# A change to a kernel

A Trainium2 kernel in raw Bass. Each change is traced through the code before it is run; then its result is given, and at the end why.

## The inputs

From the reference program:

~~~python
kernel_name = 'mk_adj_preln_d1_adj_r2_b2a7dd'
_drawn_inputs = setup_inputs
def setup_inputs(seed: int=0):
    np.random.seed(seed)
    _w = jnp.asarray
    def _rec_inputs():
        import jax
        import jax.numpy as jnp
        _gk = jax.random.key(seed)
        x = 7.22e-05 + 1 * jax.random.normal(jax.random.fold_in(_gk, 1), (4096, 512), jnp.float32)
        _a = jax.random.bernoulli(jax.random.fold_in(_gk, 2), 0.00195312, (4096, 4096))
        _a = jnp.logical_or(_a, jnp.swapaxes(_a, -1, -2))
        _a = jnp.logical_or(_a, jnp.eye(4096, dtype=bool))
        _af = _a.astype(jnp.float32)
        adj = _af
        return (x, adj)
    x, adj = _rec_inputs()
    def _L0_gnn_setup():
        import jax, jax.numpy as jnp
        import numpy as np
        N = 4096
        D = 512
        key = jax.random.key(seed)
        ks = jax.random.split(key, 13)
        w_scale = 1.0 / np.sqrt(D)
        inp = {'query': jax.random.normal(ks[0], (N, D), dtype=jnp.float32), 'key': jax.random.normal(ks[1], (N, D), dtype=jnp.float32), 'value': jax.random.normal(ks[2], (N, D), dtype=jnp.float32), 'adj_matrix': jax.random.randint(ks[3], (N, N), 0, 2).astype(jnp.float32), 'Wq': jax.random.normal(ks[4], (D, D), dtype=jnp.float32) * w_scale, 'bq': jax.random.normal(ks[5], (D,), dtype=jnp.float32) * 0.01, 'Wk': jax.random.normal(ks[6], (D, D), dtype=jnp.float32) * w_scale, 'bk': jax.random.normal(ks[7], (D,), dtype=jnp.float32) * 0.01, 'Wv': jax.random.normal(ks[8], (D, D), dtype=jnp.float32) * w_scale, 'bv': jax.random.normal(ks[9], (D,), dtype=jnp.float32) * 0.01, 'Wm': jax.random.normal(ks[10], (D, D), dtype=jnp.float32) * w_scale, 'bm': jax.random.normal(ks[11], (D,), dtype=jnp.float32) * 0.01}
        return inp
    _L0_gnn_all = _L0_gnn_setup()
    _L0_gnn_in = {k: v for k, v in _L0_gnn_all.items() if k in ('key', 'value', 'Wq', 'bq', 'Wk', 'bk', 'Wv', 'bv', 'Wm', 'bm')}
    del _L0_gnn_all
    return {'x': x, 'adj': adj, 'L0_gnn_key': _L0_gnn_in['key'], 'L0_gnn_value': _L0_gnn_in['value'], 'L0_gnn_Wq': _L0_gnn_in['Wq'], 'L0_gnn_bq': _L0_gnn_in['bq'], 'L0_gnn_Wk': _L0_gnn_in['Wk'], 'L0_gnn_bk': _L0_gnn_in['bk'], 'L0_gnn_Wv': _L0_gnn_in['Wv'], 'L0_gnn_bv': _L0_gnn_in['bv'], 'L0_gnn_Wm': _L0_gnn_in['Wm'], 'L0_gnn_bm': _L0_gnn_in['bm']}
def setup_inputs(seed=0):
    import zlib
    import numpy as np
    out = dict(_drawn_inputs(seed))
    spreads = {}
    factors = {'L0_gnn_bq': 64.0, 'L0_gnn_bk': 64.0, 'L0_gnn_bv': 6.089, 'L0_gnn_bm': 5.69}
    for name, (base, spread) in spreads.items():
        noise = np.random.default_rng([zlib.crc32(name.encode()), seed]).standard_normal(out[name].shape)
        drawn = base * np.exp(spread * noise) if base else spread * noise
        out[name] = jnp.asarray(drawn.astype(out[name].dtype))
    for name, factor in factors.items():
        out[name] = (out[name] * factor).astype(out[name].dtype)
    return out
~~~

## The kernel

This version passes the check below. Parts that the changes do not touch are left out, as marked.

~~~python
import concourse.bass as bass
from concourse import mybir
from contextlib import ExitStack
def adjacency_attention(nc, x, adj, key, value, Wq, bq, Wk, bk, Wv, bv, Wm, bm, out):
    fp32 = mybir.dt.float32
    fp16 = mybir.dt.float16
    bf16 = mybir.dt.bfloat16
    i32 = mybir.dt.int32
    ALU = mybir.AluOpType
    ACT = mybir.ActivationFunctionType
    X = mybir.AxisListType.X
    ABSMAX = bass.bass_isa.ReduceOp.absmax
    P = 128
    N, D = x.shape
    M = key.shape[0]
    ND = D // P
    CW = 512
    CM = CW // P
    NC = M // CW
    NB = N // P
# ... lines 21 to 26 stand in the diff
    ADJ_SLOTS = 4
    EPS = 1e-5
    ROOT = float(N) ** 0.5
    TOP = 8192.0
    PSCALE = 16384.0
    EXPONENT = 0x7F800000
    assert ROOT == 64.0 and NC == 8 and N % (2 * P) == 0 and M % CW == 0 and D == 4 * P
    ctx = ExitStack()
    with ctx:
        def sb(name, shape, dt=fp32):
            return ctx.enter_context(nc.sbuf_tensor(name, shape, dt))
        def sem(name):
            return ctx.enter_context(nc.semaphore(name))
        Kbuf = sb("Kbuf", [P, NC * 2048])
        Vbuf = sb("Vbuf", [P, M // P * D])
        Zbuf = sb("Zbuf", [P, 2, NC * CW])
        adjb = sb("adjb", [P, ADJ_SLOTS, CW])
# ... lines 44 to 58 stand in the diff
        wcol = sb("wcol", [P, ND + 1])
        wpair = sb("wpair", [P, ND, 2], fp16)
        ksum = sb("ksum", [P, NC])
        vsum = sb("vsum", [P, NC + 2])
        wmax = sb("wmax", [P, 2, 4])
        ast, bst, wst = sb("ast", [P, 7]), sb("bst", [P, 7]), sb("wst", [P, 7])
# ... lines 65 to 69 left out
        mhalf, half = sb("mhalf", [P, 1]), sb("half", [P, 1])
        hscale = sb("hscale", [P, 1])
        eps = sb("eps", [P, 1])
        qst = sb("qst", [P, 6])
        rs = sb("rs", [P, 2, 4])
        unit = sb("unit", [P, 2])
# ... lines 76 to 82 stand in the diff
        T = [bank("T0"), bank("T1")]
        O = [bank("O0"), bank("O1")]
        M0, M1 = bank("M0"), bank("M1")
        z0, z1 = Zbuf[:, 0, :], Zbuf[:, 1, :]
        def weight(z, at):
            return z[:, at:at + ND * D].rearrange("p (k d) -> p k d", k=ND)
        Wq_sb, Wk_sb = weight(z0, 0), weight(z0, ND * D)
# ... lines 90 to 96 stand in the diff
        FILLS = ["A"] * ND + ["Wm^T"] * ND + ["B"] * (ND - 1) + [0] * ND + ["B", "bias"]
        for g in range(1, NC):
            FILLS += [g] * ND
        FIRST_KEYS = 2
        def read_by_act(n):
            return FILLS[n] == "Wm^T"
# ... lines 103 to 109 left out
        def k_stage(g):
            at = Kbuf[:, (g + 1) * 2048:(g + 2) * 2048] if g < NC - 1 else z1[:, 2048:4096]
            return at.rearrange("p (j d) -> p j d", j=CM)
        def k_pair(g, half, s):
            at = (g * 2 + half) * ND * CW + s * CW
            return Kbuf[:, :].bitcast(fp16)[:, at:at + CW]
        V_PARTS = [(g * CM, CM) for g in range(NC - 1)] + [(M // P - 4, 2), (M // P - 2, 1), (M // P - 1, 1)]
        def v_stage(j, n=1):
            if j >= M // P - 2:
                return (xr, osb)[j - (M // P - 2)][:, :]
            return Vbuf[:, (j + 2) * D:(j + 2 + n) * D]
# ... lines 121 to 126 stand in the diff
        m_in, wv_in, bm_in = sem("m_in"), sem("wv_in"), sem("bm_in")
        b_in = sem("b_in")
        k_in = [sem(f"k_in{g}") for g in range(NC)]
        v_in = [sem(f"v_in{g}") for g in range(len(V_PARTS))]
        x_in = sem("x_in")
        x2_in = sem("x2_in")
        adj_in = [sem(f"adj_in{s}") for s in range(ADJ_SLOTS)]
        stored = sem("stored")
        ident_ready = sem("ident_ready")
# ... lines 136 to 156 left out
        v_root = sem("v_root")
        ounit_ready = sem("ounit_ready")
        v_hi = sem("v_hi")
        v_ready = sem("v_ready")
        bn_ready = sem("bn_ready")
        stats_ready = sem("stats_ready")
# ... lines 163 to 170 stand in the diff
        qp_done = sem("qp_done")
# ... lines 172 to 178 stand in the diff
        abs_ready = sem("abs_ready")
        drop_ready = sem("drop_ready")
        cmax_ready = sem("cmax_ready")
        rowmax_ready = sem("rowmax_ready")
        smax_ready = sem("smax_ready")
        exp_done = sem("exp_done")
# ... lines 185 to 193 stand in the diff
        xr_ready = sem("xr_ready")
        res_ready = sem("res_ready")
        Q_SMALL = 10
        def wait(eng, s, v):
            if not (isinstance(v, int) and v <= 0):
                eng.wait_ge(s, v)
        class Step:
            def __init__(self, i, j):
                self.t, self.j, self.c, self.p = PASS * i + j, j, j % NC, (j // NC) % 2
                self.b = 2 * i + j // NC
                fixed = isinstance(i, int)
                t, b = (self.t, self.b) if fixed else (PASS + j, 2 + j // NC)
# ... lines 206 to 211 stand in the diff
                self.has_exp = b >= 1 and (not late or b - 1 < NB)
# ... lines 213 to 219 stand in the diff
        def run(engine, step):
            for i in range(FIRST):
                for j in range(PASS):
                    step(Step(i, j))
            with engine.Fori(FIRST, NPASS - 1) as i:
                for j in range(PASS):
                    step(Step(i, j))
            for j in range(PASS):
# ... lines 228 to 232 left out
        def _(sp):
            def load_adj(b, c, slot):
                sp.dma_start(adjb[:, slot, :], adj[bass.ds(b * P, P), c * CW:(c + 1) * CW])\
                    .then_inc(adj_in[slot], 16)
            kv = key.rearrange("(g j p) d -> g p j d", p=P, j=CM)
# ... lines 238 to 242 left out
            sp.dma_start(xq[:, :], x[0:P, :]).then_inc(x_in, 16)
            sp.dma_start(Wm_sb, Wm.rearrange("(k p) d -> p k d", p=P)).then_inc(m_in, 16)
            sp.dma_start(Wv_sb, Wv.rearrange("(p k) d -> p k d", k=ND)).then_inc(wv_in, 16)
            for g in range(NC):
# ... lines 247 to 255 left out
            sp.dma_start(xq[:, :], x[P:2 * P, :]).then_inc(x_in, 16)
            def step(s):
                if s.has_scores and s.more_adj:
                    wait(sp, z1_ready, s.t + 1)
                    load_adj(s.b + (s.c + ADJ_SLOTS) // NC, (s.c + ADJ_SLOTS) % NC, s.j % ADJ_SLOTS)
                if s.c == 0 and s.has_out:
# ... lines 262 to 264 left out
                if s.c == 6 and s.more_x:
                    wait(sp, qTp_done, s.b + 2)
                    sp.dma_start(xq[:, :], x[bass.ds((s.b + 2) * P, P), :]).then_inc(x_in, 16)
                if s.c == 7 and s.has_out:
# ... lines 269 to 276 left out
        def _(pool):
            pool.memset(mhalf[:, :], -0.5)
            pool.memset(half[:, :], 0.5)
            pool.memset(hscale[:, :], HS)
            pool.memset(eps[:, :], EPS)
            pool.memset(ident[:, :], 0.0).then_inc(ident_ready, 1)
# ... lines 283 to 288 stand in the diff
                wait(pool, var_ready, n)
                nc.gpsimd.tensor_tensor(rstd[:, 1:2], rstd[:, 0:1], mhalf[:, :], ALU.pow).then_inc(root_ready, 1)
                wait(pool, root_ready, n)
                nc.gpsimd.tensor_tensor(rstd[:, 2:3], rstd[:, 1:2], hscale[:, :], ALU.mult).then_inc(rstd_ready, 1)
            rstd_of(1)
            def over_rows(dst, src, ready, done):
# ... lines 295 to 302 left out
            def step(s):
                if s.c == 0 and s.has_prep:
# ... lines 305 to 309 left out
                if s.c == 2 and s.has_out:
                    wait(pool, x2_in, 16 * (s.b - 1))
                    nc.gpsimd.tensor_tensor(xr[:, :], xr[:, :], obias[:, :], ALU.add).then_inc(xr_ready, 1)
            run(pool, step)
        @block.tensor
        def _(pe):
            def split_product(ps, lhs, rhs, start, stop):
                nc.tensor.matmul(ps, lhs[0], rhs[0], start=start, stop=False)
# ... lines 318 to 343 stand in the diff
                if fill >= len(START):
                    by_act = read_by_act(fill - len(START))
                    pe.wait_ge(start_act if by_act else start_dve, reads(fill - len(START), by_act))
                return START[fill % len(START)]
            def filled(last):
                nonlocal fill
                last.then_inc(start_mm, 1)
                fill += 1
            for k in range(ND):
                pe.wait_ge(w_in[k], 32)
                for s in range(ND):
                    last = nc.tensor.matmul(START[s][:, :], Wq_sb[:, k, s * P:(s + 1) * P], Wk_sb[:, k, :],
                                            start=(k == 0), stop=(k == ND - 1))
                    if k == ND - 1:
                        filled(last)
            pe.wait_ge(reps_ready, 1)
            for k in range(ND):
                last = nc.tensor.matmul(S[0][:, :], bqrep[:, k, :], Wk_sb[:, k, :], start=(k == 0), stop=(k == ND - 1))
            last.then_inc(aside_mm, 1)
            for s in range(ND + 1):
                for k in range(ND):
# ... lines 365 to 371 stand in the diff
            for k in range(ND):
                ps = bank_of_next()
                for s in range(ND):
                    last = nc.tensor.transpose(blk(ps, s), wmv[:, s, k, :], ident[:, :])
                filled(last)
            pe.wait_ge(start_dve, ND)
# ... lines 378 to 380 left out
            def product_b(s):
# ... lines 382 to 384 left out
                for k in range(ND):
                    last = nc.tensor.matmul(ps[:, :], Wv_sb[:, k, s * P:(s + 1) * P], WmT[:, k, :],
                                            start=(k == 0), stop=(k == ND - 1))
                filled(last)
            def transpose_key(g):
                pe.wait_ge(k_in[g], 16)
                for s in range(ND):
                    ps = bank_of_next()
                    for m in range(CM):
                        last = nc.tensor.transpose(blk(ps, m), k_stage(g)[:, m, s * P:(s + 1) * P], ident[:, :])
                    filled(last)
            for s in range(ND - 1):
                product_b(s)
            transpose_key(0)
            product_b(ND - 1)
            ps = bank_of_next()
# ... lines 401 to 407 stand in the diff
                if s.has_scores:
                    if s.c == 0:
                        wait(pe, q_ready, s.b + 1)
                    if isinstance(s.t, int) and s.t < NC:
                        pe.wait_ge(start_dve, reads(last_fill(s.t), False))
                    if isinstance(s.t, int) and s.t == 0:
# ... lines 414 to 443 stand in the diff
                if s.c == 2 and s.has_prep:
                    transpose_x(s.b + 2)
                if s.c == 3 and s.has_prep:
# ... lines 447 to 465 stand in the diff
        @block.scalar
        def _(act):
            act.dma_start(bqc[:, :], bq.rearrange("(p k) -> p k", k=ND)).then_inc(b_in, 16)
# ... lines 469 to 481 stand in the diff
                act.wait_ge(start_mm, fill + 1)
                nc.scalar.activation(dst, START[fill % len(START)][:, :], ACT.Copy, scale=scale).then_inc(start_hi, 1)
                fill += 1
            def key_high(g):
                for s in range(ND):
                    high_of(k_pair(g, 0, s), kst[:, 4:5])
            def square_key(g):
                act.wait_ge(k_in[g], 16)
                if g > 0:
                    act.wait_ge(k_sum, g)
# ... lines 492 to 497 stand in the diff
            act.wait_ge(aside_mm, 1)
            nc.scalar.activation(qbias[:, :], S[0][:, :], ACT.Copy).then_inc(aside_read, 1)
# ... lines 500 to 506 stand in the diff
                fill += 1
            for g in range(1, NC - ND + 1):
                square_key(g)
            act.wait_ge(b_small, 5)
            for s in range(ND - 1):
                high_of(B_sb[:, 0, s, :], bst[:, 4:5])
# ... lines 513 to 521 stand in the diff
                j, m = V_PARTS[g]
# ... lines 523 to 529 stand in the diff
                    act.wait_ge(v_small, 5)
                if j >= 2:
# ... lines 532 to 552 stand in the diff
                        wait(act, smax_ready, 2 * s.b)
# ... lines 554 to 571 stand in the diff
            def row_stats(n):
                wait(dve, x_in, 16 * n)
                nc.vector.bn_stats(bn[:, :], xq[:, :]).then_inc(bn_ready, 1)
            def mean_var():
                nc.vector.bn_aggr(mv[:, :], bn[:, :]).then_inc(stats_ready, 1)
            def normalise(n):
                wait(dve, rstd_ready, n)
                nc.vector.tensor_scalar(xq[:, :], xq[:, :], mv[:, 0:1], rstd[:, 2:3], ALU.subtract, ALU.mult)\
                    .then_inc(xn_ready, 1)
            def row_scales(n, p):
                first = Q_SMALL * (n - 1)
                wait(dve, qp_done, n)
                nc.vector.scalar_tensor_tensor(out=xq[:, :], in0=M1[:, :], scalar=ast[:, 5:6], in1=qbias[:, :],
                                               op0=ALU.mult, op1=ALU.add).then_inc(q_small, 1)
                wait(dve, q_small, first + 1)
                nc.vector.tensor_reduce(qst[:, 0:1], xq[:, :], X, ALU.max, apply_absolute_value=True).then_inc(q_small, 1)
                nc.vector.tensor_reduce(qst[:, 4:5], M0[:, 0:2], X, ALU.add).then_inc(q_small, 1)
                wait(dve, q_small, first + 2)
                nc.vector.tensor_scalar_max(qst[:, 1:2], qst[:, 0:1], 2.0 ** -20).then_inc(q_small, 1)
                wait(dve, q_small, first + 3)
                nc.vector.tensor_scalar(qst[:, 5:6], qst[:, 4:5], wst[:, 5:6], wcol[:, ND:ND + 1],
                                        ALU.mult, ALU.add).then_inc(q_small, 1)
                wait(dve, q_small, first + 4)
                nc.vector.tensor_scalar(qst[:, 2:3].bitcast(i32), qst[:, 1:2].bitcast(i32), EXPONENT, None,
                                        ALU.bitwise_and).then_inc(q_small, 1)
                wait(dve, q_small, first + 6)
                nc.vector.reciprocal(qst[:, 3:4], qst[:, 2:3]).then_inc(q_small, 1)
                nc.vector.tensor_scalar(unit[:, p:p + 1], qst[:, 2:3], kunit, None, ALU.mult).then_inc(q_small, 1)
                wait(dve, q_small, first + 7)
                nc.vector.tensor_scalar(rs[:, p, 0:1], qst[:, 3:4], kper, None, ALU.mult).then_inc(q_small, 1)
                wait(dve, q_small, first + 9)
# ... lines 603 to 622 stand in the diff
            dve.wait_ge(ident_ready, 2)
            for k in range(ND):
                nc.vector.tensor_scalar(bqrep[:, k, :], ident[:, :], 0.0, bqc[:, k:k + 1], ALU.mult, ALU.add)
                last = nc.vector.tensor_scalar(bvrep[:, k, :], ident[:, :], 0.0, bvc[:, k:k + 1], ALU.mult, ALU.add)
            last.then_inc(reps_ready, 1)
            row_stats(1)
# ... lines 629 to 634 stand in the diff
                nc.vector.tensor_scalar(st[:, 2:3].bitcast(i32), st[:, 0:1].bitcast(i32), EXPONENT, None,
                                        ALU.bitwise_and).then_inc(chain, 1)
                dve.wait_ge(chain, 3)
                nc.vector.reciprocal(st[:, 3:4], st[:, 2:3]).then_inc(chain, 1)
                nc.vector.tensor_scalar(st[:, 5:6], st[:, 2:3], unit_of, None, ALU.mult)
                dve.wait_ge(chain, 4)
                nc.vector.tensor_scalar(st[:, 4:5], st[:, 3:4], top, None, ALU.mult)
                nc.vector.tensor_scalar(st[:, 6:7], st[:, 3:4], 1.0 / unit_of, None, ALU.mult).then_inc(chain, 1)
            fill = 0
            def low_of(high, low, scale):
                nonlocal fill
                dve.wait_ge(start_hi, sum(f not in ("Wm^T", "bias") for f in FILLS[:fill + 1]))
                nc.vector.scalar_tensor_tensor(out=low, in0=START[fill % len(START)][:, :], scalar=scale, in1=high,
                                               op0=ALU.mult, op1=ALU.subtract).then_inc(start_dve, 1)
                fill += 1
            def largest(at, weights):
                for n, w in enumerate(weights):
                    last = nc.vector.tensor_reduce(wmax[:, 0, at + n:at + n + 1], w.rearrange("p k d -> p (k d)"), X,
                                                   ALU.max, apply_absolute_value=True)
                last.then_inc(wmax_ready, 1)
            def scale_of_product(st, chain, at, n, unit_of):
                dve.wait_ge(wmax_all, n)
                nc.vector.tensor_tensor(st[:, 1:2], wmax[:, 1, at:at + 1], wmax[:, 1, at + 1:at + 2], ALU.mult)\
                    .then_inc(chain, 1)
                dve.wait_ge(chain, 1)
                scale_of(st, chain, 2.0 ** -40, 2 * TOP / D, unit_of)
# ... lines 661 to 663 left out
            scale_of_product(ast, a_small, 0, 1, D / (2 * TOP) / HS)
            for s in range(ND):
                low_of(A_sb[:, 0, s, :], A_sb[:, 1, s, :], ast[:, 4:5])
            dve.wait_ge(aside_read, 2)
            nc.vector.tensor_reduce(wst[:, 0:1], wcol[:, 0:ND], X, ALU.max, apply_absolute_value=True).then_inc(w_small, 1)
            dve.wait_ge(w_all, 1)
            scale_of(wst, w_small, 2.0 ** -40, TOP, 1.0 / (TOP * HS))
            dve.wait_ge(w_small, 5)
            nc.vector.tensor_scalar(wpair[:, :, 0], wcol[:, 0:ND], wst[:, 4:5], None, ALU.mult).then_inc(w_hi, 1)
# ... lines 673 to 679 stand in the diff
            scale_of_product(bst, b_small, 2, 2, D / (2 * TOP))
            fill += ND
            def key_low(g):
                for s in range(ND):
                    low_of(k_pair(g, 0, s), k_pair(g, 1, s), kscale)
            for s in range(ND - 1):
                low_of(B_sb[:, 0, s, :], B_sb[:, 1, s, :], bst[:, 4:5])
            dve.wait_ge(k_sum, NC)
            nc.vector.tensor_reduce(kst[:, 0:1], ksum[:, :], X, ALU.max).then_inc(k_small, 1)
            dve.wait_ge(k_all, 1)
            scale_of(kst, k_small, 2.0 ** -40, TOP, 1.0 / (TOP * TOP * ROOT))
# ... lines 691 to 702 stand in the diff
                dve.wait_ge(v_hi, j + 1)
                nc.vector.scalar_tensor_tensor(out=v_pair(j, 1), in0=v_stage(j), scalar=vscale,
                                               in1=v_pair(j, 0), op0=ALU.mult, op1=ALU.subtract).then_inc(v_ready, 1)
# ... lines 706 to 711 stand in the diff
                    if s.c == 0:
                        wait(dve, q_small, Q_SMALL * (s.b + 1))
                        if s.has_prep:
# ... lines 715 to 721 stand in the diff
                        .then_inc(z1_ready, 1)
                if s.c == 0 and s.has_prep:
                    mean_var()
                if s.has_max:
                    if not s.has_scores:
                        wait(dve, drop_ready, s.t)
                    q, c = (s.j - 1) // NC % 2, (s.j - 1) % NC
                    last = Zbuf[:, q, c * CW:(c + 1) * CW]
                    nc.vector.tensor_tensor_reduce(out=last, in0=drop[:, :], in1=last, scale=1.0, scalar=-3.4e38,
                                                   op0=ALU.add, op1=ALU.max, accum_out=cmx[:, q, c:c + 1])\
                        .then_inc(cmax_ready, 1)
                    if s.c == 0:
                        wait(dve, cmax_ready, s.t)
                        nc.vector.tensor_reduce(smx[:, q, 0:1], cmx[:, q, :], X, ALU.max).then_inc(rowmax_ready, 1)
                        wait(dve, exp_done, NPAIR * (s.b - 2))
                        nc.vector.tensor_copy(smx[:, q, 2:3], unit[:, q:q + 1]).then_inc(smax_ready, 1)
# ... lines 738 to 750 stand in the diff
                    for j in range((s.t - V_FIRST) * CM, (s.t - V_FIRST + 1) * CM):
                        value_low(j)
                if s.has_scores:
                    wait(dve, abs_ready, s.t + 1)
                    nc.vector.tensor_scalar(drop[:, :], drop[:, :], rs[:, r, 1:2], rs[:, r, 2:3], ALU.is_lt, ALU.mult)\
                        .then_inc(drop_ready, 1)
                if isinstance(s.t, int):
                    if s.t == V_FIRST - 1:
# ... lines 759 to 761 left out
                        scale_of(vst, v_small, 2.0 ** -40, 2 * TOP, 1.0 / (2 * TOP))
                        dve.wait_ge(v_small, 5)
                        nc.vector.tensor_tensor(ounit[:, :], vst[:, 5:6], bst[:, 5:6], ALU.mult).then_inc(ounit_ready, 1)
                if s.c == 1 and s.has_prep:
                    normalise(s.b + 2)
                if s.c == 1 and s.has_out:
# ... lines 768 to 788 stand in the diff
                    if isinstance(s.t, int):
                        dve.wait_ge(ounit_ready, 1)
                    nc.vector.scalar_tensor_tensor(out=xr[:, :], in0=M1[:, :], scalar=ounit[:, :], in1=xr[:, :],
                                                   op0=ALU.mult, op1=ALU.add).then_inc(res_ready, 1)
            run(dve, step)
# ... lines 794 to 813 left out
~~~

## The check

Each version is built for the chip and then run in the instruction-level simulator with its race detector on. The run must end, and the outputs must be finite and agree with the reference within bounds. A version can fail by a data race, a semaphore race, a deadlock, NaN or inf, wrong values, a read of memory that it has not written, or a refusal by the build. The simulator fills memory that was never written with NaN and refuses most reads of bytes that still belong to an earlier tile.

## Change 1, to the kernel above

~~~diff
--- before.py
+++ after.py
@@ -21,6 +21,7 @@
     STEPS = NB * NC
     PASS = 2 * NC
     NPASS = STEPS // PASS
+    LAG_P = 8
     LAG_T = 9
     LAG_V = 10
     NPAIR = NC // 2
@@ -44,15 +45,16 @@
         A_sb = sb("A_sb", [P, 2, ND, D], fp16)
         B_sb = sb("B_sb", [P, 2, ND, D], fp16)
         xq = sb("xq", [P, D])
-        ho = sb("ho", [P, 2, ND, P], fp16)
+        ho = sb("ho", [P, 2, D], fp16)
         osb = sb("osb", [P, D])
         xr = sb("xr", [P, D])
-        qT = sb("qT", [P, 2, 2, ND, P], fp16)
-        pT = sb("pT", [P, 2, 2, CM, P], fp16)
+        qT = sb("qT", [P, 2, 2, D], fp16)
+        pT = sb("pT", [P, 2, 2, CW], fp16)
         drop = sb("drop", [P, CW])
         qbias = sb("qbias", [P, D])
         obias = sb("obias", [P, D])
         ident = sb("ident", [P, P])
+        ident16 = sb("ident16", [P, P], fp16)
         bqc = sb("bqc", [P, ND])
         bkc = sb("bkc", [P, ND])
         bvc = sb("bvc", [P, ND])
@@ -76,7 +78,7 @@
         cmx = sb("cmx", [P, 2, NC])
         smx = sb("smx", [P, 2, 3])
         psums = sb("psums", [P, 2, NPAIR])
-        rsum = sb("rsum", [P, 2])
+        rsum = sb("rsum", [P, 3])
         def bank(name):
             return ctx.enter_context(nc.psum_tensor(name, [P, 512], fp32))
         S = [bank("S0"), bank("S1")]
@@ -90,7 +92,7 @@
         Wv_sb = weight(z1, 0)
         Wm_sb = weight(B_sb[:, :, :, :].rearrange("p a k d -> p (a k d)").bitcast(fp32), 0)
         WmT = weight(z0, ND * D)
-        bqrep = pT[:, :, :, :, :].rearrange("p a b m n -> p (a b m n)").bitcast(fp32)[:, 0:ND * P]\
+        bqrep = pT[:, :, :, :].rearrange("p a b n -> p (a b n)").bitcast(fp32)[:, 0:ND * P]\
             .rearrange("p (k n) -> p k n", k=ND)
         bvrep = osb[:, :].rearrange("p (k n) -> p k n", k=ND)
         START = [T[0], T[1], O[0], O[1]]
@@ -121,6 +123,14 @@
         def v_pair(j, half):
             at = (2 * j + half) * D
             return Vbuf[:, :].bitcast(fp16)[:, at:at + D]
+        def p_pair(r, c):
+            at = Zbuf[:, r, (c - 1) * CW:c * CW] if c > 0 else Zbuf[:, 1 - r, (NC - 1) * CW:NC * CW]
+            return at.bitcast(fp16)
+        o_pair = osb[:, :].bitcast(fp16)
+        def pairs(ap):
+            return ap[:, :].bitcast(fp16)
+        def both(ap):
+            return ap.rearrange("p a n -> p (a n)")
         def blk(ap, s):
             return ap[:, s * P:(s + 1) * P]
         w_in = [sem(f"w_in{k}") for k in range(ND)]
@@ -163,8 +173,8 @@
         var_ready = sem("var_ready")
         root_ready = sem("root_ready")
         rstd_ready = sem("rstd_ready")
-        h_hi = sem("h_hi")
-        oT_hi = sem("oT_hi")
+        h_hi, h_lo = sem("h_hi"), sem("h_lo")
+        o_hi, o_lo = sem("o_hi"), sem("o_lo")
         xn_ready = sem("xn_ready")
         xT_done = sem("xT_done")
         hT_ready = sem("hT_ready")
@@ -172,7 +182,7 @@
         q_small = sem("q_small")
         q_scaled = sem("q_scaled")
         qTp_done = sem("qTp_done")
-        q_hi = sem("q_hi")
+        q_hi, q_lo = sem("q_hi"), sem("q_lo")
         q_ready = sem("q_ready")
         scores_done = sem("scores_done")
         z1_ready = sem("z1_ready")
@@ -185,9 +195,9 @@
         pT_done = sem("pT_done")
         p_hi = sem("p_hi")
         p_lo = sem("p_lo")
+        pT_ready = sem("pT_ready")
         pv_done = sem("pv_done")
         rsum_ready = sem("rsum_ready")
-        osb_ready = sem("osb_ready")
         oTp_done = sem("oTp_done")
         oT_ready = sem("oT_ready")
         outp_done = sem("outp_done")
@@ -206,6 +216,7 @@
                 late = fixed and i > 0
                 self.has_scores = not late or t < STEPS
                 self.has_max = t >= 1 and (not late or t - 1 < STEPS)
+                self.has_P = t >= LAG_P and (not late or t - LAG_P < STEPS)
                 self.has_T = t >= LAG_T and (not late or t - LAG_T < STEPS)
                 self.has_V = t >= LAG_V and (not late or t - LAG_V < STEPS)
                 self.has_prep = not late or b + 1 < NB
@@ -213,7 +224,7 @@
                 self.has_out = b >= 2 and (not late or b - 2 < NB)
                 self.more_adj = not late or t + ADJ_SLOTS < STEPS
                 self.more_x = not late or b + 2 < NB
-                self.pair = NPAIR * 2 * i + (j - LAG_T) // 2
+                self.pair = NPAIR * 2 * i + (j - LAG_P) // 2
                 self.adj_n = (PASS // ADJ_SLOTS) * i + j // ADJ_SLOTS
         LAST = LAG_V + 5
         FIRST = 2
@@ -283,6 +294,8 @@
             pool.wait_ge(ident_ready, 1)
             pool.affine_select(out=ident[:, :], in_=ident[:, :], compare_op=ALU.not_equal, fill=1.0,
                                base=0, pattern=[[-1, P]], channel_multiplier=1).then_inc(ident_ready, 1)
+            pool.wait_ge(ident_ready, 2)
+            nc.gpsimd.tensor_copy(ident16[:, :], ident[:, :]).then_inc(ident_ready, 1)
             def rstd_of(n):
                 wait(pool, stats_ready, n)
                 nc.gpsimd.tensor_tensor(rstd[:, 0:1], mv[:, 1:2], eps[:, :], ALU.add).then_inc(var_ready, 1)
@@ -318,26 +331,26 @@
                 nc.tensor.matmul(ps, lhs[0], rhs[1], start=False, stop=False)
                 return nc.tensor.matmul(ps, lhs[1], rhs[0], start=False, stop=stop)
             def transpose_x(n):
-                wait(pe, xn_ready, n)
+                wait(pe, h_lo, n)
                 wait(pe, q_ready, n - 1)
-                for s in range(ND):
-                    last = nc.tensor.transpose(blk(M0, s), blk(xq, s), ident[:, :])
+                for s in range(2 * ND):
+                    last = nc.tensor.transpose(blk(pairs(M0), s), blk(both(ho[:, :, :]), s), ident16[:, :])
                 last.then_inc(xT_done, 1)
             def project_q(n, out_before):
                 wait(pe, hT_ready, n)
                 for h in range(2):
                     for s in range(ND):
-                        nc.tensor.matmul(M0[:, 0:2], ho[:, h, s, :], wpair[:, s, :],
+                        nc.tensor.matmul(M0[:, 0:2], blk(ho[:, h, :], s), wpair[:, s, :],
                                          start=(h == 0 and s == 0), stop=(h == 1 and s == ND - 1))
                 wait(pe, res_ready, out_before)
                 for s in range(ND):
-                    last = split_product(M1[:, :], [ho[:, h, s, :] for h in range(2)],
+                    last = split_product(M1[:, :], [blk(ho[:, h, :], s) for h in range(2)],
                                          [A_sb[:, h, s, :] for h in range(2)], s == 0, s == ND - 1)
                 last.then_inc(qp_done, 1)
-            def transpose_q(n):
-                wait(pe, q_scaled, n)
-                for s in range(ND):
-                    last = nc.tensor.transpose(blk(M0, s), blk(xq, s), ident[:, :])
+            def transpose_q(n, p):
+                wait(pe, q_lo, n)
+                for s in range(2 * ND):
+                    last = nc.tensor.transpose(blk(pairs(M0), s), blk(both(qT[:, p, :, :]), s), ident16[:, :])
                 last.then_inc(qTp_done, 1)
             fill = 0
             def bank_of_next():
@@ -365,7 +378,7 @@
                     lhs = Wq_sb[:, k, s * P:(s + 1) * P] if s < ND else bqrep[:, k, :]
                     last = nc.tensor.matmul(S[1][:, s:s + 1], lhs, bkc[:, k:k + 1], start=(k == 0), stop=(k == ND - 1))
             last.then_inc(aside_mm, 1)
-            pe.wait_ge(ident_ready, 2)
+            pe.wait_ge(ident_ready, 3)
             transpose_x(1)
             pe.wait_ge(m_in, 16)
             wmv = Wm_sb.rearrange("f s (e k) -> f s k e", k=ND)
@@ -401,7 +414,7 @@
             for k in range(ND):
                 last = nc.tensor.matmul(ps[:, :], bvrep[:, k, :], WmT[:, k, :], start=(k == 0), stop=(k == ND - 1))
             filled(last)
-            transpose_q(1)
+            transpose_q(1, 0)
             for g in range(1, FIRST_KEYS):
                 transpose_key(g)
             def step(s):
@@ -414,30 +427,29 @@
                         pe.wait_ge(aside_read, 2)
                     wait(pe, z1_ready, s.t - 1)
                     for f in range(ND):
-                        last = split_product(S[s.j % 2][:, :], [qT[:, s.p, h, f, :] for h in range(2)],
+                        last = split_product(S[s.j % 2][:, :], [blk(qT[:, s.p, h, :], f) for h in range(2)],
                                              [k_pair(s.c, h, f) for h in range(2)], f == 0, f == ND - 1)
                     last.then_inc(scores_done, 1)
                 if isinstance(s.t, int) and s.t < NC - FIRST_KEYS:
                     transpose_key(s.t + FIRST_KEYS)
                 if s.has_T:
                     ju = s.j - LAG_T
-                    if ju % 2 == 0:
-                        wait(pe, exp_done, s.pair + 1)
-                    wait(pe, p_lo, s.t - LAG_T - 1)
-                    probs = Zbuf[:, (ju // NC) % 2, (ju % NC) * CW:(ju % NC + 1) * CW]
-                    for m in range(CM):
-                        last = nc.tensor.transpose(blk(T[ju % 2], m), blk(probs, m), ident[:, :])
+                    wait(pe, p_lo, s.t - LAG_T + 1)
+                    wait(pe, pT_ready, s.t - LAG_T - 1)
+                    probs = p_pair((ju // NC) % 2, ju % NC)
+                    for m in range(2 * CM):
+                        last = nc.tensor.transpose(blk(pairs(T[ju % 2]), m), blk(probs, m), ident16[:, :])
                     last.then_inc(pT_done, 1)
                 if s.has_V:
                     jw = s.j - LAG_V
-                    wait(pe, p_lo, s.t - LAG_V + 1)
+                    wait(pe, pT_ready, s.t - LAG_V + 1)
                     if jw % NC == 0:
-                        wait(pe, osb_ready, s.b - 2)
+                        wait(pe, o_lo, s.b - 2)
                     if isinstance(s.t, int) and s.t < PASS:
                         wait(pe, v_ready, (jw + 1) * CM if s.t < PASS - 1 else M // P)
                     for m in range(CM):
                         tile = (jw % NC) * CM + m
-                        last = split_product(O[(jw // NC) % 2][:, :], [pT[:, jw % 2, h, m, :] for h in range(2)],
+                        last = split_product(O[(jw // NC) % 2][:, :], [blk(pT[:, jw % 2, h, :], m) for h in range(2)],
                                              [v_pair(tile, h) for h in range(2)],
                                              jw % NC == 0 and m == 0, jw % NC == NC - 1 and m == CM - 1)
                     last.then_inc(pv_done, 1)
@@ -447,19 +459,19 @@
                     project_q(s.b + 2, s.b - 2)
                 if s.c == 4 and s.has_out:
                     o = s.b - 2
-                    wait(pe, osb_ready, o + 1)
+                    wait(pe, o_lo, o + 1)
                     if s.has_prep:
                         wait(pe, q_small, Q_SMALL * (s.b + 1) + 1)
                     wait(pe, res_ready, o)
-                    for f in range(ND):
-                        last = nc.tensor.transpose(blk(M1, f), blk(osb, f), ident[:, :])
+                    for f in range(2 * ND):
+                        last = nc.tensor.transpose(blk(pairs(M1), f), blk(o_pair, f), ident16[:, :])
                     last.then_inc(oTp_done, 1)
                 if s.c == 5 and s.has_prep:
-                    transpose_q(s.b + 2)
+                    transpose_q(s.b + 2, 1 - s.p)
                 if s.c == 6 and s.has_out:
                     wait(pe, oT_ready, s.b - 1)
                     for f in range(ND):
-                        last = split_product(M1[:, :], [ho[:, h, f, :] for h in range(2)],
+                        last = split_product(M1[:, :], [blk(ho[:, h, :], f) for h in range(2)],
                                              [B_sb[:, h, f, :] for h in range(2)], f == 0, f == ND - 1)
                     last.then_inc(outp_done, 1)
             run(pe, step)
@@ -469,13 +481,20 @@
             act.dma_start(bkc[:, :], bk.rearrange("(p k) -> p k", k=ND)).then_inc(b_in, 16)
             act.dma_start(bvc[:, :], bv.rearrange("(p k) -> p k", k=ND)).then_inc(b_in, 16)
             act.dma_start(obias[:, :], bm.partition_broadcast(P)).then_inc(bm_in, 16)
-            def h_T(n, out_before):
+            def h_high(n, out_before):
+                wait(act, xn_ready, n)
+                wait(act, outp_done, out_before)
+                nc.scalar.activation(ho[:, 0, :], xq[:, :], ACT.Relu).then_inc(h_hi, 1)
+            def h_T(n):
                 wait(act, xT_done, n)
-                wait(act, outp_done, out_before)
-                nc.scalar.activation(ho[:, 0, :, :].rearrange("p s n -> p (s n)"), M0[:, :], ACT.Relu).then_inc(h_hi, 1)
-            def q_high(n, p):
+                nc.scalar.activation(both(ho[:, :, :]), pairs(M0), ACT.Copy).then_inc(hT_ready, 1)
+            def q_high(n, p, scores_before):
+                wait(act, q_scaled, n)
+                wait(act, scores_done, scores_before)
+                nc.scalar.activation(qT[:, p, 0, :], xq[:, :], ACT.Copy, scale=qst[:, 3:4]).then_inc(q_hi, 1)
+            def q_T(n, p):
                 wait(act, qTp_done, n)
-                nc.scalar.activation(qT[:, p, 0, :, :].rearrange("p s n -> p (s n)"), M0[:, :], ACT.Copy).then_inc(q_hi, 1)
+                nc.scalar.activation(both(qT[:, p, :, :]), pairs(M0), ACT.Copy).then_inc(q_ready, 1)
             fill = 0
             def high_of(dst, scale):
                 nonlocal fill
@@ -492,6 +511,7 @@
                 scrap = Kbuf[:, 0:2048].bitcast(bf16)[:, 0:CM * D]
                 nc.scalar.activation(scrap, k_stage(g).rearrange("p j d -> p (j d)"), ACT.Square,
                                      accum_out=ksum[:, g:g + 1]).then_inc(k_sum, 1)
+            h_high(1, 0)
             act.wait_ge(a_small, 5)
             for s in range(ND):
                 high_of(A_sb[:, 0, s, :], ast[:, 4:5])
@@ -500,7 +520,7 @@
             square_key(0)
             act.wait_ge(aside_mm, 2)
             nc.scalar.activation(wcol[:, :], S[1][:, 0:ND + 1], ACT.Copy, scale=1.0 / ROOT).then_inc(aside_read, 1)
-            h_T(1, 0)
+            h_T(1)
             for k in range(ND):
                 act.wait_ge(start_mm, fill + 1)
                 nc.scalar.activation(WmT[:, k, :], START[fill % len(START)][:, :], ACT.Copy).then_inc(start_act, 1)
@@ -513,9 +533,10 @@
                 square_key(NC - ND + 1 + s)
             act.wait_ge(k_small, 5)
             key_high(0)
+            q_high(1, 0, 0)
             high_of(B_sb[:, 0, ND - 1, :], bst[:, 4:5])
             fill += 1
-            q_high(1, 0)
+            q_T(1, 0)
             for g in range(1, FIRST_KEYS):
                 key_high(g)
             def square_value(g):
@@ -523,7 +544,7 @@
                 act.wait_ge(v_in[g], 16)
                 if g > 0:
                     act.wait_ge(v_sum, g)
-                scrap = pT[:, :, :, :, :].rearrange("p a b m n -> p (a b m n)").bitcast(bf16)[:, 0:m * D]
+                scrap = pT[:, :, :, :].rearrange("p a b n -> p (a b n)").bitcast(bf16)[:, 0:m * D]
                 nc.scalar.activation(scrap, v_stage(j, m), ACT.Square, accum_out=vsum[:, g:g + 1]).then_inc(v_sum, 1)
             def value_high(j):
                 if j == 0:
@@ -532,21 +553,20 @@
                     act.wait_ge(v_ready, j - 1)
                 nc.scalar.activation(v_pair(j, 0), v_stage(j), ACT.Copy, scale=vst[:, 4:5]).then_inc(v_hi, 1)
             def step(s):
+                if s.has_scores:
+                    wait(act, z1_ready, s.t + 1)
+                    wait(act, cmax_ready, s.t)
+                    nc.scalar.activation(drop[:, :], Zbuf[:, s.p, s.c * CW:(s.c + 1) * CW], ACT.Abs).then_inc(abs_ready, 1)
                 if s.has_T:
                     ju = s.j - LAG_T
                     wait(act, pT_done, s.t - LAG_T + 1)
                     wait(act, pv_done, s.t - LAG_T - 1)
-                    nc.scalar.activation(pT[:, ju % 2, 0, :, :].rearrange("p m n -> p (m n)"), T[ju % 2][:, :],
-                                         ACT.Copy, scale=PSCALE).then_inc(p_hi, 1)
+                    nc.scalar.activation(both(pT[:, ju % 2, :, :]), pairs(T[ju % 2]), ACT.Copy).then_inc(pT_ready, 1)
                 if isinstance(s.t, int) and s.t < NC - FIRST_KEYS:
                     key_high(s.t + FIRST_KEYS)
                 if isinstance(s.t, int) and V_FIRST <= s.t < V_FIRST + NC:
                     for j in range((s.t - V_FIRST) * CM, (s.t - V_FIRST + 1) * CM):
                         value_high(j)
-                if s.has_scores:
-                    wait(act, z1_ready, s.t + 1)
-                    wait(act, cmax_ready, s.t)
-                    nc.scalar.activation(drop[:, :], Zbuf[:, s.p, s.c * CW:(s.c + 1) * CW], ACT.Abs).then_inc(abs_ready, 1)
                 if s.c % 2 == 0 and s.has_exp:
                     k, pp = s.c // 2, 1 - s.p
                     if k == 0:
@@ -554,18 +574,35 @@
                     at = Zbuf[:, pp, 2 * k * CW:2 * (k + 1) * CW]
                     nc.scalar.activation(at, at, ACT.Exp, bias=smx[:, pp, 1:2], scale=smx[:, pp, 2:3],
                                          accum_out=psums[:, pp, k:k + 1]).then_inc(exp_done, 1)
+                if s.has_P:
+                    r, c = 1 - s.p, s.c
+                    if c % 2 == 0:
+                        wait(act, exp_done, s.pair + 1)
+                    wait(act, p_lo, s.t - LAG_P)
+                    nc.scalar.activation(p_pair(r, c)[:, 0:CW], Zbuf[:, r, c * CW:(c + 1) * CW], ACT.Copy, scale=PSCALE)\
+                        .then_inc(p_hi, 1)
                 if isinstance(s.t, int) and s.t < V_FIRST:
                     for g in range(V_SQUARES[s.t], V_SQUARES[s.t + 1]):
                         square_value(g)
+                if s.c == 1 and s.has_prep:
+                    h_high(s.b + 2, s.b - 2)
+                if s.c == 2 and s.has_out:
+                    o, q = s.b - 2, s.p
+                    wait(act, rsum_ready, 3 * o + 3)
+                    wait(act, pv_done, NC * (o + 1))
+                    wait(act, oTp_done, o)
+                    nc.scalar.activation(o_pair[:, 0:D], O[q][:, :], ACT.Copy, scale=rsum[:, 2:3]).then_inc(o_hi, 1)
                 if s.c == 2 and s.has_prep:
-                    h_T(s.b + 2, s.b - 2)
+                    h_T(s.b + 2)
+                if s.c == 4 and s.has_prep:
+                    q_high(s.b + 2, 1 - s.p, NC * s.b)
                 if s.c == 4 and s.has_out:
                     wait(act, oTp_done, s.b - 1)
                     if s.has_prep:
                         wait(act, qp_done, s.b + 2)
-                    nc.scalar.activation(ho[:, 0, :, :].rearrange("p s n -> p (s n)"), M1[:, :], ACT.Copy).then_inc(oT_hi, 1)
+                    nc.scalar.activation(both(ho[:, :, :]), pairs(M1), ACT.Copy).then_inc(oT_ready, 1)
                 if s.c == 5 and s.has_prep:
-                    q_high(s.b + 2, 1 - s.p)
+                    q_T(s.b + 2, 1 - s.p)
             run(act, step)
         @block.vector
         def _(dve):
@@ -603,20 +640,15 @@
                 nc.vector.tensor_scalar(rs[:, p, 3:4], qst[:, 5:6], rs[:, p, 0:1], None, ALU.mult)
                 nc.vector.tensor_scalar(rs[:, p, 1:2], rs[:, p, 0:1], 1e-5, None, ALU.mult)
                 nc.vector.tensor_scalar(rs[:, p, 2:3], rs[:, p, 0:1], -1e9, None, ALU.mult).then_inc(q_small, 1)
-                nc.vector.tensor_scalar(xq[:, :], xq[:, :], qst[:, 3:4], TOP, ALU.mult, ALU.mult).then_inc(q_scaled, 1)
+                nc.vector.tensor_scalar(qst[:, 3:4], qst[:, 3:4], TOP, None, ALU.mult).then_inc(q_scaled, 1)
             def h_low(n):
                 wait(dve, h_hi, n)
-                nc.vector.scalar_tensor_tensor(out=ho[:, 1, :, :].rearrange("p s n -> p (s n)"), in0=M0[:, :], scalar=0.0,
-                                               in1=ho[:, 0, :, :].rearrange("p s n -> p (s n)"),
-                                               op0=ALU.max, op1=ALU.subtract).then_inc(hT_ready, 1)
-            def oT_low(n):
-                wait(dve, oT_hi, n)
-                nc.vector.tensor_tensor(ho[:, 1, :, :].rearrange("p s n -> p (s n)"), M1[:, :],
-                                        ho[:, 0, :, :].rearrange("p s n -> p (s n)"), ALU.subtract).then_inc(oT_ready, 1)
+                nc.vector.scalar_tensor_tensor(out=ho[:, 1, :], in0=xq[:, :], scalar=0.0, in1=ho[:, 0, :],
+                                               op0=ALU.max, op1=ALU.subtract).then_inc(h_lo, 1)
             def q_low(n, p):
                 wait(dve, q_hi, n)
-                nc.vector.tensor_tensor(qT[:, p, 1, :, :].rearrange("p s n -> p (s n)"), M0[:, :],
-                                        qT[:, p, 0, :, :].rearrange("p s n -> p (s n)"), ALU.subtract).then_inc(q_ready, 1)
+                nc.vector.scalar_tensor_tensor(out=qT[:, p, 1, :], in0=xq[:, :], scalar=qst[:, 3:4], in1=qT[:, p, 0, :],
+                                               op0=ALU.mult, op1=ALU.subtract).then_inc(q_lo, 1)
             kscale, kunit, kper = kst[:, 4:5], kst[:, 5:6], kst[:, 6:7]
             vscale = vst[:, 4:5]
             dve.wait_ge(b_in, 48)
@@ -629,6 +661,7 @@
             dve.wait_ge(bn_ready, 1)
             mean_var()
             normalise(1)
+            h_low(1)
             def scale_of(st, chain, least, top, unit_of):
                 nc.vector.tensor_scalar_max(st[:, 0:1], st[:, 1:2], least).then_inc(chain, 1)
                 dve.wait_ge(chain, 2)
@@ -673,7 +706,6 @@
             dve.wait_ge(w_hi, 1)
             nc.vector.scalar_tensor_tensor(out=wpair[:, :, 1], in0=wcol[:, 0:ND], scalar=wst[:, 4:5], in1=wpair[:, :, 0],
                                            op0=ALU.mult, op1=ALU.subtract).then_inc(w_ready, 1)
-            h_low(1)
             dve.wait_ge(m_in, 16)
             dve.wait_ge(wv_in, 16)
             largest(2, (Wm_sb, Wv_sb))
@@ -691,12 +723,12 @@
             dve.wait_ge(k_small, 5)
             row_scales(1, 0)
             key_low(0)
+            q_low(1, 0)
             low_of(B_sb[:, 0, ND - 1, :], B_sb[:, 1, ND - 1, :], bst[:, 4:5])
             dve.wait_ge(bm_in, 16)
             dve.wait_ge(start_mm, fill + 1)
             nc.vector.tensor_tensor(obias[:, :], START[fill % len(START)][:, :], obias[:, :], ALU.add).then_inc(start_dve, 1)
             fill += 1
-            q_low(1, 0)
             for g in range(1, FIRST_KEYS):
                 key_low(g)
             def value_low(j):
@@ -706,6 +738,20 @@
             def step(s):
                 r = s.p
                 z = Zbuf[:, r, s.c * CW:(s.c + 1) * CW]
+                if s.has_T:
+                    c, q = (s.j - LAG_T) % NC, ((s.j - LAG_T) // NC) % 2
+                    wait(dve, p_hi, s.t - LAG_T + 1)
+                    nc.vector.scalar_tensor_tensor(out=p_pair(q, c)[:, CW:2 * CW], in0=Zbuf[:, q, c * CW:(c + 1) * CW],
+                                                   scalar=PSCALE, in1=p_pair(q, c)[:, 0:CW],
+                                                   op0=ALU.mult, op1=ALU.subtract).then_inc(p_lo, 1)
+                if s.c == 2 and s.has_prep:
+                    h_low(s.b + 2)
+                if s.c == 3 and s.has_out:
+                    wait(dve, o_hi, s.b - 1)
+                    nc.vector.scalar_tensor_tensor(out=o_pair[:, D:2 * D], in0=O[s.p][:, :], scalar=rsum[:, 2:3],
+                                                   in1=o_pair[:, 0:D], op0=ALU.mult, op1=ALU.subtract).then_inc(o_lo, 1)
+                if s.c == 5 and s.has_prep:
+                    q_low(s.b + 2, 1 - s.p)
                 if s.c == 0 and s.has_prep:
                     row_stats(s.b + 2)
                 if s.has_scores:
@@ -715,7 +761,7 @@
                             wait(dve, bn_ready, s.b + 2)
                     wait(dve, scores_done, s.t + 1)
                     wait(dve, adj_in[s.j % ADJ_SLOTS], 16 * (s.adj_n + 1))
-                    wait(dve, pT_done, s.t - PASS + 1)
+                    wait(dve, pT_done, s.t - PASS + 2)
                     wait(dve, drop_ready, s.t)
                     nc.vector.scalar_tensor_tensor(out=z, in0=S[s.j % 2][:, :], scalar=rs[:, r, 3:4],
                                                    in1=adjb[:, s.j % ADJ_SLOTS, :], op0=ALU.add, op1=ALU.mult)\
@@ -738,13 +784,6 @@
                         wait(dve, rowmax_ready, s.b)
                         nc.vector.tensor_scalar(smx[:, q, 1:2], smx[:, q, 0:1], unit[:, q:q + 1], -1.0,
                                                 ALU.mult, ALU.mult).then_inc(smax_ready, 1)
-                if s.has_T:
-                    ju = s.j - LAG_T
-                    wait(dve, p_hi, s.t - LAG_T + 1)
-                    nc.vector.scalar_tensor_tensor(out=pT[:, ju % 2, 1, :, :].rearrange("p m n -> p (m n)"),
-                                                   in0=T[ju % 2][:, :], scalar=PSCALE,
-                                                   in1=pT[:, ju % 2, 0, :, :].rearrange("p m n -> p (m n)"),
-                                                   op0=ALU.mult, op1=ALU.subtract).then_inc(p_lo, 1)
                 if isinstance(s.t, int) and s.t < NC - FIRST_KEYS:
                     key_low(s.t + FIRST_KEYS)
                 if isinstance(s.t, int) and V_FIRST <= s.t < V_FIRST + NC:
@@ -768,21 +807,12 @@
                     o, q = s.b - 2, s.p
                     wait(dve, exp_done, NPAIR * (o + 1))
                     nc.vector.tensor_reduce(rsum[:, 0:1], psums[:, q, :], X, ALU.add).then_inc(rsum_ready, 1)
-                    wait(dve, rsum_ready, 2 * o + 1)
+                    wait(dve, rsum_ready, 3 * o + 1)
                     nc.vector.reciprocal(rsum[:, 1:2], rsum[:, 0:1]).then_inc(rsum_ready, 1)
-                    wait(dve, rsum_ready, 2 * o + 2)
-                    wait(dve, pv_done, NC * (o + 1))
-                    wait(dve, oTp_done, o)
-                    nc.vector.tensor_scalar(osb[:, :], O[q][:, :], rsum[:, 1:2], 1.0 / PSCALE, ALU.mult, ALU.mult)\
-                        .then_inc(osb_ready, 1)
-                if s.c == 2 and s.has_prep:
-                    h_low(s.b + 2)
+                    wait(dve, rsum_ready, 3 * o + 2)
+                    nc.vector.tensor_scalar(rsum[:, 2:3], rsum[:, 1:2], 1.0 / PSCALE, None, ALU.mult).then_inc(rsum_ready, 1)
                 if s.c == 3 and s.has_prep:
                     row_scales(s.b + 2, 1 - s.p)
-                if s.c == 4 and s.has_out:
-                    oT_low(s.b - 1)
-                if s.c == 5 and s.has_prep:
-                    q_low(s.b + 2, 1 - s.p)
                 if s.c == 6 and s.has_out:
                     wait(dve, outp_done, s.b - 1)
                     wait(dve, xr_ready, s.b - 1)
~~~

### Trace

**Step 1. The hunks.**
- LAG_P = 8 is added. `ho`, `qT` and `pT` are flattened. `ident16` is new, and `rsum` has 3 columns.
- `p_pair` puts fp16 pairs into Zbuf, `o_pair` puts them into osb, and `pairs` views a bank as 1024 fp16.
- Semaphores h_lo, o_hi, o_lo, q_lo and pT_ready come in. oT_hi and osb_ready go.
- Step gets `has_P`, and `pair` is counted from LAG_P. Pool writes `ident16`, ident_ready 3.
- PE makes eight fp16 transposes per bank (M0, M1, T), with new waits.
- ACT makes the high halves before the transpose and copies banks back whole. Its abs moves to the step's front.
- DVE makes low halves from SBUF or O. p_lo, h_low, o_lo and q_low move to the step's front. The z wait becomes `s.t - PASS + 2`.

**Step 2. Space and legality.** Growth is 256 + 4 bytes, near the limit. The large tensors in KiB are Kbuf 64, Vbuf 64, Zbuf 32, adjb 8, A 8, B 8, xq 2, ho 2, osb 2, xr 2, qT 4, pT 4, drop/qbias/obias 6, ident 0.5 and ident16 0.25. That is 206.75 KiB = 211712 bytes. The usable space is about 208 KiB, leaving about 1,100. The small printed tensors, each rounded to 32 bytes, with an allowance for the hidden ones, come to about 960. It fits, though some declarations are left out.

Eight blocks of 128 fp16 are 2048 bytes, exactly one bank. The Trainium skill's PSUM page says a 2-byte transpose writes aligned pairs properly at unit step with even runs, and these runs are 128. ACT and DVE only read PSUM here, and narrow reads are allowed. Each DVE operation has one PSUM tensor input at most. Input and identity are both fp16.

**Step 3. Does p_pair overwrite live data?** In block B the P step c handles chunk c of block B-1, row r = 1 - s.p. For c > 0 it writes slot c-1, whose fp32 data ACT and DVE must have read. `wait(act, p_lo, s.t - LAG_P)` asks for all earlier indices: at t=9, p_lo >= 1 covers chunk 0. DVE's p_lo itself waited p_hi, so ACT's read is covered too. For c = 0 the target is slot 7 of row s.p. At t=16 that held block 0's chunk 7 (index 7), and p_lo >= 8 covers it. At t=8 it is row 1, slot 7, once the staging for key 7. ACT's `key_high(7)` at t=5 waited start_mm for those transposes. Closed.

**Step 4. Is a pair overwritten by the next z?** z at step t, slot c, lands on the pair of chunk index t-16+1. Its transpose makes pT_done = t-14, and the wait is `s.t - PASS + 2` = t-14. At t=15, slot 7 of row 1 holds index 0's pair, and the wait is 1. At t=16, slot 0 of row 0 holds index 1's pair, and the wait is 2. Exact in both places, and the transpose had itself waited for p_lo.

**Step 5. Exp against pairs.** Exp k at c=2k writes slots 2k and 2k+1. P at c=2k then writes slot 2k-1 and at c=2k+1 slot 2k. `pair` is 0 at t=8, 4 at t=16 and 8i-4 at j=0, so `exp_done >= pair+1` names the right exp. Odd chunks follow the even wait on the same engine. DVE gets exp's data through p_hi. The order holds.

**Step 6. T and pT reuse.** Index u = t-9 uses T[u%2]. PE waits `pT_ready >= t-10`, the reader of u-2. ACT waits `pv_done >= t-10`, the PV reader of pT's same half. PV waits `pT_ready >= t-9`. The removed exp wait on PE is implied by p_lo. No gap is left.

**Step 7. The x path.** h_high waits xn_ready and outp_done (b-2), so ho is free. h_low follows h_hi, transpose_x follows h_lo, and h_T overwrites ho only after xT_done. M0: transpose_x waits q_ready n-1 (ACT's read), and project_q waits hT_ready. row_scales overwrites xq after qp_done, which lies behind h_lo. All readers finish first.

**Step 8. The q path.** The in-place `qst[:, 3:4]` multiply runs after `q_small >= first+9`, past the rs reader. q_high waits q_scaled and `scores_done >= NC*b`: at block b it writes half 1-s.p, last read by block b-1, whose scores end at 8b. q_low waits q_hi, which makes the scalar visible to DVE as well; the skill warns that same-engine read-after-write needs a semaphore, and this gives it. The transpose waits q_lo, and DVE's M0 read ended before via q_small. The xq reload waits qTp_done. Magnitudes stay as before: at most 2 * 8192.

**Step 9. The output path.** rsum counts three per block: 3o+1, 3o+2, 3o+3. o_hi waits 3o+3, pv_done 8(o+1) and oTp_done o. o_lo waits o_hi. PV's start at c=2 waits `o_lo >= b-2`, which is block b-3, the last user of that O bank. M1's copy into ho waits oTp_done and qp_done. The final product waits oT_ready. rsum is rewritten at the next c=1, after DVE has waited o_hi and finished o_lo behind the PE chain that feeds later steps. The staging use of osb for value tile 31 ends before v_ready 32, which PE waits for before pv_done reaches ACT.

**Step 10. Deadlock?** DVE step t opens with p_lo waiting p_hi t-8, made in ACT step t-1. ACT's P in step t waits p_lo from DVE's front of step t. ACT abs needs z1 and cmax of step t, which DVE issues before its drop wait. c=1: DVE normalise, then ACT h_high. c=2: DVE h_low, PE transpose_x, ACT h_T. c=3: PE project_q, DVE row_scales. c=4: ACT q_high. c=5: DVE q_low, PE, ACT q_T. Each arrow goes forward. ACT key_high after abs needs only DVE work standing before key_low. No cycle.

**Step 11. Setup and tail.** ACT's h_high(1,0) precedes the A fills; DVE's normalise(1) and h_low(1) precede scale work. q_high(1) follows key_high(0), and DVE runs row_scales(1), key_low(0), q_low(1) in that order, so the fills PE needs are released. PE's `ident_ready >= 3` covers ident16. The tail runs P for j 0 to 7, T to 8, V to 9. The project_q(1) call is left out, but h_T(1) feeds it earlier on ACT.

**Step 12. Weighing.** The riskiest new access is P's c=0 write into the other row's slot 7; `p_lo` on ACT and `s.t - PASS + 2` on DVE close it. The remaining doubts are the tight space and unseen lines. A pass is expected.

Verdict before the run: it passes the check (chance of passing: 87 in 100).

### Result

The version passed the check.

## Why change 1 passed

A near version deadlocked:

~~~text
DeadlockException: Deadlock detected!
simulate(): machine quiescent with 71 timeline(s) still parked — deadlock:
  core 0 I-3767: parked on SemWait { wait: SyncWait { sync_type: semaphore, id: 135, ant_name: Some("start_mm"), wait_mode: sem_ge_imm, wait_value: Some(16), wait_reg: None }, receive_overhead_ns: 8 }
  core 0 I-433: parked on SemWait { wait: SyncWait { sync_type: semaphore, id: 162, ant_name: Some("stats_ready"), wait_mode: sem_ge_imm, wait_value: Some(2), wait_reg: None }, receive_overhead_ns: 35 }
[cut]
~~~

From that version to this one:

~~~diff
--- before.py
+++ after.py
@@ -534,7 +534,7 @@
             act.wait_ge(k_small, 5)
             key_high(0)
+            q_high(1, 0, 0)
             high_of(B_sb[:, 0, ND - 1, :], bst[:, 4:5])
             fill += 1
-            q_high(1, 0, 0)
             q_T(1, 0)
             for g in range(1, FIRST_KEYS):
@@ -723,6 +723,6 @@
             dve.wait_ge(k_small, 5)
             row_scales(1, 0)
+            key_low(0)
             q_low(1, 0)
-            key_low(0)
             low_of(B_sb[:, 0, ND - 1, :], B_sb[:, 1, ND - 1, :], bst[:, 4:5])
             dve.wait_ge(bm_in, 16)
~~~

The near version broke in setup. FILLS puts key 0 at indices 11 to 14 and the last B product at 15. PE must find that bank free: fill 15 reuses START[3], so `bank_of_next` waits for DVE's read of fill 11, the first read in `key_low(0)`.

The near version had `high_of(B_sb[:, 0, ND - 1, :], ...)` before `q_high` on ACT, and `q_low(1, 0)` before `key_low(0)` on DVE. ACT waits `start_mm` for 16, the count of fill 15. PE waits for `key_low(0)`, DVE waits in `q_low` for `q_hi`, and `q_hi` stands behind ACT's wait. The message prints `start_mm` with wait value 16. That the instruction is this `high_of` is likely. `stats_ready` at 2 follows: the second `mean_var()` lies in DVE's steps, never reached.

This version puts `q_high(1, 0, 0)` before that `high_of`, so it needs only `q_scaled`, and puts `key_low(0)` before `q_low(1, 0)`, so fill 11's bank is released first. By the printed waits, either move alone breaks this cycle; neither alone was run. The rule comes from the code: a wait must not stand before the work its producer needs. In the loop, `wait(dve, pT_done, s.t - PASS + 2)` keeps each pair in Zbuf until its transpose has read it, and `wait(act, p_lo, s.t - LAG_P)` keeps the fp32 data under the next pair until both halves have been made from it.

On a chip. No chip run of this version is shown, and a pass in the simulator leaves that open.

The trace in hindsight. The forecast was right. Step 11 decided it: it read DVE's order `row_scales(1)`, `key_low(0)`, `q_low(1)` and saw that the fills are released. On ACT's side it placed `q_high(1)` after `key_high(0)` but did not weigh it against `high_of` waiting `start_mm` 16, nor did it name fill 15 and fill 11; step 12 ranked the slot 7 write as riskiest instead. The recounts agree: 211712 bytes for the large tensors, about 1,100 left, waits of 1 and 2 at t=15 and t=16, `pair` 0 and 4 at t=8 and t=16. Step 2 rested on an allowance for small tensors whose declarations are not printed and step 11 on the unseen `project_q(1)` call; the pass settles both for this build and simulation.

To carry over. When a split or transposed stage moves in a setup sequence that shares a ring of banks, list for each engine the wait before and after it, and check that no producer needs a bank whose reader stands behind that wait.
